# A change to a kernel

A Trainium2 kernel in raw Bass. Each change is traced through the code before it is run; then its result is given, and at the end why.

## The inputs

From the reference program:

~~~python
kernel_name = 'mk_prb_d1_jaxref_r8_79e585'
~~~

The reference program's inputs, by name, type and shape:

~~~text
L0_attn_X: float32 [2, 1024, 128]
L0_attn_Wq: float32 [16, 128, 128]
L0_attn_bq: float32 [16, 128]
L0_attn_Wk: float32 [16, 128, 128]
L0_attn_bk: float32 [16, 128]
L0_attn_Wv: float32 [16, 128, 64]
L0_attn_bv: float32 [16, 64]
L0_attn_Wo: float32 [1024, 128]
L0_attn_bo: float32 [128]
L0_attn_gamma: float32 [128]
L0_attn_beta: float32 [128]
L0_attn_lam: float32 []
L0_ffn_alpha: float32 []
L0_ffn_w_gate: float32 [128, 8]
L0_ffn_b_gate: float32 [8]
L0_ffn_W1m: float32 [128, 512]
L0_ffn_b1m: float32 [512]
L0_ffn_W2m: float32 [512, 128]
L0_ffn_b2m: float32 [128]
L0_ffn_W1e: float32 [8, 128, 512]
L0_ffn_b1e: float32 [8, 512]
L0_ffn_W2e: float32 [8, 512, 128]
L0_ffn_b2e: float32 [8, 128]
~~~

## The kernel

This version passes the check below.

~~~python
from contextlib import ExitStack
import concourse.bass as bass
from concourse import mybir
F32 = mybir.dt.float32
F32R = mybir.dt.float32r
U32 = mybir.dt.uint32
ALU = mybir.AluOpType
ACT = mybir.ActivationFunctionType
AX = mybir.AxisListType
P = 128
B, S, E = 2, 1024, 128
H, D = 16, 64
TOK = B * S
NT = TOK // P
TB = S // P
IT = B * H
STEPS = IT * TB
QB = 4
KC = S // P
HID, NEXP, TOPK = 512, 8, 2
HC = HID // P
SETS = 1 + B * TOPK
LAG = 3
BANK = 512
UNITS = B * (1 + TOPK) * HC
SET_STEPS = 3 + 2 * SETS + 4 * B
OUT_LAG = 4
SQRT_AT = 5
BODY = 2 * TB
PROJ_AT = (2, 6)
SPLIT_W_AT = 7
W_COLS = 5 * D
LN_EPS = 1e-5
OUT_SCALE = 0.2
QK_SCALE = 0.125
def build(nc, X, Wq, bq, Wk, bk, Wv, bv, Wo, bo, gamma, beta, lam,
          alpha, w_gate, b_gate, W1m, b1m, W2m, b2m, W1e, b1e, W2e, b2e, out):
    v_scratch = nc.dram_tensor("v_scratch", (NT, P, H * D), F32, kind="Internal").ap()
    gate_scratch = nc.dram_tensor("gate_scratch", (1, B * TOPK), F32, kind="Internal").ap()
    with ExitStack() as ctx:
        def sb(name, cols, dt=F32):
            return ctx.enter_context(nc.sbuf_tensor(name, [P, cols], dt))
        def sem(name):
            return ctx.enter_context(nc.semaphore(name))
        x_all = sb("x_all", NT * E)
        x3 = x_all[:, :].rearrange("p (t e) -> p t e", e=E)
        xT_hi = sb("xT_hi", TOK, F32R)
        xT_lo = sb("xT_lo", TOK, F32R)
        y_acc = sb("y_acc", NT * E)
        y3 = y_acc[:, :].rearrange("p (t e) -> p t e", e=E)
        wo_dup = sb("wo_dup", H * E)
        wo3 = wo_dup[:, :].rearrange("p (h e) -> p h e", e=E)
        work = sb("work", 4096)
        pt = sb("pt", 8192)
        q_hi, q_lo = sb("q_hi", 2 * S, F32R), sb("q_lo", 2 * S, F32R)
        qx_hi, qx_lo = sb("qx_hi", 2 * S, F32R), sb("qx_lo", 2 * S, F32R)
        k_hi, k_lo = sb("k_hi", 2 * S, F32R), sb("k_lo", 2 * S, F32R)
        v_h = sb("v_h", 2 * KC * D)
        p_mix = sb("p_mix", 4 * S)
        o_t = sb("o_t", 2 * BANK)
        ident = sb("ident", P)
        w1_raw = sb("w1_raw", SETS * HID)
        w2 = sb("w2", SETS * HC * E)
        wqk_raw = sb("wqk_raw", W_COLS)
        wqk_hi = sb("wqk_hi", W_COLS, F32R)
        wqk_lo = sb("wqk_lo", W_COLS, F32R)
        qk_bias = sb("qk_bias", 6 * H)
        bq_in, bk_in, bkx_in = (qk_bias[:, i * H:(i + 1) * H] for i in range(3))
        bias_of = qk_bias[:, 3 * H:6 * H]
        b1_col = sb("b1_col", SETS * HC)
        b2_bc = sb("b2_bc", SETS * E)
        gb_bc = sb("gb_bc", 3 * E)
        small = sb("small", 256)
        top_idx = sb("top_idx", 8, U32)
        sum_x, mean_x, var_x = (small[:, i * NT:(i + 1) * NT] for i in range(3))
        std_x, rstd_x, tmp_x = (small[:, i * NT:(i + 1) * NT] for i in range(3, 6))
        rowsum = small[:, 96:100]
        mean_tok = small[:, 100:102]
        lam_neg = small[:, 102:103]
        a_mix = small[:, 103:104]
        a_rest = small[:, 104:105]
        coef = small[:, 105:105 + SETS]
        gates = small[:, 116:120]
        logit, prob = small[0:B, 120:128], small[0:B, 128:136]
        lg_max, lg_sum = small[0:B, 136:137], small[0:B, 137:138]
        top8 = small[0:B, 138:146]
        gate_w = small[0:B, 146:148]
        bg_bc = small[0:B, 148:156]
        neg_max = small[:, 160:164]
        l_sum = small[:, 164:172]
        l1_neg = small[:, 172:176]
        l_inv = small[:, 176:176 + 32]
        wg = small[:, 208:216]
        lam_in = small[:, 216:217]
        al_in = small[:, 217:218]
        bias_now = [small[:, 236 + 3 * i:239 + 3 * i] for i in range(2)]
        zero, eighth = small[:, 242:243], small[:, 243:244]
        e2_buf = work[:, :]
        pt4 = pt[:, :].rearrange("p (n c q) -> p n c q", n=2, c=KC)
        vh4 = v_h[:, :].rearrange("p (n c d) -> p n c d", n=2, c=KC)
        bv_bc = o_t[:, :]
        wv_raw = w1_raw[:, 0:H * D]
        wv_hi, wv_lo = k_hi[:, S:S + H * D], k_lo[:, S:S + H * D]
        v_st = pt[:, :].rearrange("p (t n) -> p t n", t=TB)
        w1_hi, w1_lo = ([t[i // 2][:, i % 2 * HID:(i % 2 + 1) * HID] for i in range(SETS)]
                        for t in ((q_hi, qx_hi, k_hi), (q_lo, qx_lo, k_lo)))
        hidden = [pt[:, i * S:(i + 1) * S] for i in range(4)]
        y_sq = pt[:, 4 * S:6 * S].rearrange("p (t e) -> p t e", e=E)
        w1r3 = w1_raw[:, :].rearrange("p (s n) -> p s n", s=SETS)
        w24 = w2[:, :].rearrange("p (s c e) -> p s c e", s=SETS, c=HC)
        ps = ctx.enter_context(nc.psum_tensor("ps", [P, 8 * BANK], F32))
        slot = [ps[:, i * S:(i + 1) * S] for i in range(3)]
        pt_ps = ps[:, 6 * BANK:7 * BANK]
        o_ps = ps[:, 7 * BANK:8 * BANK]
        x_loaded = [sem(f"x_loaded{b}") for b in range(B)]
        small_loaded, bias_loaded = sem("small_loaded"), sem("bias_loaded")
        wv_loaded, wo_loaded, experts_loaded = sem("wv_loaded"), sem("wo_loaded"), sem("experts_loaded")
        id_ready, ln_step, sqrt_done = sem("id_ready"), sem("ln_step"), sem("sqrt_done")
        xn_ready, xt_ps, xt_hi, xt_lo = sem("xn_ready"), sem("xt_ps"), sem("xt_hi"), sem("xt_lo")
        wv_split, v_mm, v_evac = sem("wv_split"), sem("v_mm"), sem("v_evac")
        v_stored = [sem(f"v_stored{i}") for i in range(TB)]
        route, route_mm, route_act = sem("route"), sem("route_mm"), sem("route_act")
        gates_out, gates_in, set_step = sem("gates_out"), sem("gates_in"), sem("set_step")
        bias_table, bias_ready = sem("bias_table"), sem("bias_ready")
        w_loaded, w_split, proj_mm = sem("w_loaded"), sem("w_split"), sem("proj_mm")
        hi_done, lo_done, q_crossed = sem("hi_done"), sem("lo_done"), sem("q_crossed")
        v_loaded = [sem(f"v_loaded{i}") for i in range(2)]
        s_ready, max_done, exp_done = sem("s_ready"), sem("max_done"), sem("exp_done")
        recip_done = sem("recip_done")
        scaled, mix_done = sem("scaled"), sem("mix_done")
        pt_ready, pt_evac = sem("pt_ready"), sem("pt_evac")
        pv_done, o_evac, y_mm, y_evac = sem("pv_done"), sem("o_evac"), sem("y_mm"), sem("y_evac")
        w1_split, h_mm = sem("w1_split"), sem("h_mm")
        h_done, out_mm, f_out = sem("h_done"), sem("out_mm"), sem("f_out")
        y_started, lny, lny_sqrt = sem("y_started"), sem("lny"), sem("lny_sqrt")
        stored = sem("stored")
        def after(eng, s, count):
            if not isinstance(count, int) or count > 0:
                eng.wait_ge(s, count)
        def now(g, k, lag=0):
            return not isinstance(g, int) or 0 <= g * BODY + k - lag < STEPS
        def attention(eng, step, lag, beside=None):
            for k in range(BODY):
                step(0, k)
            with eng.Fori(1, STEPS // BODY - 1) as g:
                for k in range(BODY):
                    step(g, k)
            for k in range(BODY):
                step(STEPS // BODY - 1, k)
            for k in range(lag):
                step(STEPS // BODY, k)
                if beside:
                    beside(k)
        TILES = []
        for k in range(BODY):
            TILES += [(k, 0), (k, 1)] + [(k, "proj")] * (k % TB in PROJ_AT)
        SLOT = {tile: n % 3 for n, tile in enumerate(TILES)}
        assert len(TILES) % 3 == 0
        def slot_free(g, tile):
            n = TILES.index(tile) - 3
            g, (k, what) = (g, TILES[n]) if n >= 0 else (g - 1, TILES[n])
            if isinstance(g, int) and (g < 0 or (what == "proj" and not now(g, k, -TB))):
                return None
            if what == "proj":
                return lo_done, 2 * (2 * g + k // TB) + 3 + PROJ_AT.index(k % TB)
            return exp_done, 2 * (g * BODY + k) + what + 1
        block = ctx.enter_context(nc.Block())
        @block.sync
        def _(sp):
            xv = X.rearrange("b (t p) e -> p (b t) e", p=P)
            for b in range(B):
                sp.dma_start(x3[:, b * TB:(b + 1) * TB, :], xv[:, b * TB:(b + 1) * TB, :]).then_inc(x_loaded[b], 16)
            sp.dma_start(wv_raw.rearrange("p (h d) -> p h d", h=H), Wv.rearrange("h e d -> e h d"))\
                .then_inc(wv_loaded, 16)
            sp.dma_start(bv_bc, bv.rearrange("h d -> (h d)").partition_broadcast(P)).then_inc(bias_loaded, 16)
            for i, v in enumerate((gamma, beta, bo)):
                sp.dma_start(gb_bc[:, i * E:(i + 1) * E], v.partition_broadcast(P)).then_inc(bias_loaded, 16)
            for half in range(2):
                sp.dma_start(wo3[half * D:(half + 1) * D, :, :], Wo.rearrange("(h d) e -> d h e", d=D))\
                    .then_inc(wo_loaded, 16)
            def load_set(s_, w1, b1, w2_, b2):
                sp.dma_start(w1r3[:, s_, :], w1).then_inc(experts_loaded, 16)
                sp.dma_start(w24[:, s_, :, :], w2_.rearrange("(c p) e -> p c e", p=P)).then_inc(experts_loaded, 16)
                sp.dma_start(b1_col[:, s_ * HC:(s_ + 1) * HC], b1).then_inc(experts_loaded, 16)
                sp.dma_start(b2_bc[:, s_ * E:(s_ + 1) * E], b2.partition_broadcast(P)).then_inc(experts_loaded, 16)
            sp.wait_ge(wv_split, 2)
            load_set(0, W1m, b1m, W2m, b2m)
            def cross_q(par):
                cols = slice(par * S, (par + 1) * S)
                for part, crossed in ((q_hi, qx_hi), (q_lo, qx_lo)):
                    for half in range(2):
                        sp.dma_start(crossed[half * D:(half + 1) * D, cols].bitcast(F32),
                                     part[(1 - half) * D:(2 - half) * D, cols].bitcast(F32)).then_inc(q_crossed, 16)
            def load_v(b, h, par):
                sp.dma_start(v_h[:, par * KC * D:(par + 1) * KC * D].rearrange("p (c d) -> p c d", d=D),
                             v_scratch.rearrange("(b c) p (h d) -> b h p c d", b=B, d=D)
                             [bass.ds(b, 1), bass.ds(h, 1), :, :, :].rearrange("o u p c d -> (o u p) c d"))\
                    .then_inc(v_loaded[par], 16)
            def load_w(h):
                for col, src, cols in ((0, Wk, P), (P, Wk, D), (P + D, Wq, P)):
                    sp.dma_start(wqk_raw[:, col:col + cols],
                                 src[bass.ds(h, 1), :, 0:cols].rearrange("o e c -> (o e) c")).then_inc(w_loaded, 16)
            sp.wait_ge(lo_done, 1)
            cross_q(0)
            sp.wait_ge(w_split, 3)
            load_w(1)
            for i in range(NT):
                sp.wait_ge(v_evac, 2 * i + 2)
                sp.dma_start(v_scratch[i, :, :], v_st[:, i % TB, :]).then_inc(v_stored[i % TB], 16)
            sp.wait_ge(w_split, 6)
            load_w(2)
            sp.wait_ge(route, 14)
            sp.dma_start(gate_scratch.rearrange("o (b k) -> (o b) k", b=B), gate_w).then_inc(gates_out, 16)
            for b in range(B):
                for c in range(TOPK):
                    e = sp.value_load(top_idx[b:b + 1, c:c + 1], min_val=0, max_val=NEXP - 1)
                    load_set(1 + TOPK * b + c, W1e[bass.ds(e, 1), :, :].rearrange("o a n -> (o a) n"),
                             b1e[bass.ds(e, 1), :, :].rearrange("o p c -> (o p) c"),
                             W2e[bass.ds(e, 1), :, :].rearrange("o n e -> (o n) e"),
                             b2e[bass.ds(e, 1), :].rearrange("o n -> (o n)"))
            sp.wait_ge(gates_out, 16)
            sp.dma_start(gates, gate_scratch.rearrange("o n -> (o n)").partition_broadcast(P))\
                .then_inc(gates_in, 16)
            for v in v_stored:
                sp.wait_ge(v, 16 * B)
            load_v(0, 0, 0)
            def prepare(b, n, par):
                h, next_h = n - b * H, (n + 2) % H if isinstance(n, int) else n + 2 - b * H
                sp.wait_ge(lo_done, 2 * n + 1)
                cross_q(par)
                after(sp, pv_done, 2 * n - 2)
                load_v(b, h, par)
                if isinstance(n, int) and n + 2 >= IT:
                    return
                sp.wait_ge(w_split, 3 * n + 6)
                load_w(next_h)
            prepare(0, 1, 1)
            for b in range(B):
                with sp.Fori(b * H // 2 + (b == 0), (b + 1) * H // 2 - 1) as g:
                    for par in range(2):
                        prepare(b, 2 * g + par, par)
                for par in range(2):
                    prepare(b, (b + 1) * H - 2 + par, par)
            ov = out.rearrange("b (t p) e -> p (b t) e", p=P)
            for i in range(NT // 4):
                sp.wait_ge(f_out, i + 1)
                sp.dma_start(ov[:, 4 * i:4 * i + 4, :], y3[:, 4 * i:4 * i + 4, :]).then_inc(stored, 16)
            sp.wait_ge(stored, 16 * NT // 4)
        @block.gpsimd
        def _(pool):
            pool.memset(ident[:, :], 0.0).then_inc(id_ready, 1)
            pool.wait_ge(id_ready, 1)
            pool.affine_select(out=ident[:, :], in_=ident[:, :], compare_op=ALU.not_equal, fill=1.0,
                               base=0, pattern=[[-1, P]], channel_multiplier=1).then_inc(id_ready, 1)
            pool.dma_start(wg, w_gate).then_inc(small_loaded, 16)
            pool.dma_start(bg_bc, b_gate.partition_broadcast(B)).then_inc(small_loaded, 16)
            pool.dma_start(lam_in, lam.partition_broadcast(P)).then_inc(small_loaded, 16)
            pool.dma_start(al_in, alpha.partition_broadcast(P)).then_inc(small_loaded, 16)
            pool.memset(zero, 0.0).then_inc(id_ready, 1)
            pool.memset(eighth, QK_SCALE).then_inc(id_ready, 1)
            pool.wait_ge(wv_loaded, 16)
            pool.tensor_copy(wv_hi, wv_raw).then_inc(wv_split, 1)
            pool.wait_ge(wv_split, 1)
            pool.tensor_tensor(wv_lo, wv_raw, wv_hi.bitcast(F32), ALU.subtract).then_inc(wv_split, 1)
            def split_w(n):
                pool.wait_ge(w_loaded, 48 * (n + 1))
                pool.tensor_tensor(wqk_raw[:, 3 * D:], wqk_raw[:, 3 * D:], eighth.to_broadcast([P, P]), ALU.mult)\
                    .then_inc(w_split, 1)
                after(pool, proj_mm, 2 * n)
                pool.wait_ge(w_split, 3 * n + 1)
                pool.tensor_tensor(wqk_hi[:, :], wqk_raw[:, :], zero.to_broadcast([P, W_COLS]), ALU.subtract)\
                    .then_inc(w_split, 1)
                pool.wait_ge(w_split, 3 * n + 2)
                pool.tensor_tensor(wqk_lo[:, :], wqk_raw[:, :], wqk_hi[:, :].bitcast(F32), ALU.subtract)\
                    .then_inc(w_split, 1)
            def start_y():
                pool.wait_ge(bias_loaded, 128)
                pool.tensor_copy(y3, gb_bc[:, 2 * E:3 * E].unsqueeze(1).to_broadcast([P, NT, E]))\
                    .then_inc(y_started, 1)
            bias = b2_bc[:, :].rearrange("p (s e) -> p s e", s=SETS)
            def set_weights():
                pool.wait_ge(gates_in, 16)
                pool.tensor_scalar(coef[:, 1:SETS], gates, a_rest, None, ALU.mult).then_inc(set_step, 1)
                pool.tensor_copy(coef[:, 0:1], a_mix).then_inc(set_step, 1)
                pool.wait_ge(set_step, 2)
                pool.tensor_scalar(gb_bc[:, 0:2 * E], gb_bc[:, 0:2 * E], OUT_SCALE, None, ALU.mult)\
                    .then_inc(set_step, 1)
                pool.wait_ge(experts_loaded, 64 * SETS)
                for s_ in range(SETS):
                    pool.tensor_scalar(bias[:, s_, :], bias[:, s_, :], coef[:, s_:s_ + 1], None, ALU.mult)\
                        .then_inc(set_step, 1)
            def add_biases(b):
                done = 3 + SETS + 4 * b
                first = bias[:, 1 + TOPK * b, :]
                for v in (bias[:, 2 + TOPK * b, :], bias[:, 0, :], gb_bc[:, E:2 * E]):
                    pool.wait_ge(set_step, done)
                    pool.tensor_tensor(first, first, v, ALU.add).then_inc(set_step, 1)
                    done += 1
                pool.wait_ge(set_step, done)
                xb = x3[:, b * TB:(b + 1) * TB, :]
                pool.tensor_tensor(xb, xb, first.unsqueeze(1).to_broadcast([P, TB, E]), ALU.add)\
                    .then_inc(set_step, 1)
            def scale_w2(s_):
                part = w2[:, s_ * HC * E:(s_ + 1) * HC * E]
                pool.tensor_scalar(part, part, coef[:, s_:s_ + 1], None, ALU.mult).then_inc(set_step, 1)
            pool.wait_ge(id_ready, 4)
            split_w(0)
            start_y()
            split_w(1)
            def step(g, k):
                n, km = g * BODY + k, (k - 1) % BODY
                if now(g, k, 1):
                    e1 = p_mix[:, km % 4 * S:(km % 4 + 1) * S]
                    e2 = e2_buf[:, km % 4 * S:(km % 4 + 1) * S]
                    pool.wait_ge(recip_done, 2 * n)
                    pool.tensor_scalar(e2, e2, l_inv[:, 2 * km + 1:2 * km + 2], l1_neg[:, km % 4:km % 4 + 1],
                                       ALU.mult, ALU.mult).then_inc(scaled, 1)
                    pool.wait_ge(scaled, n)
                    pool.tensor_tensor(e1, e1, e2, ALU.add).then_inc(mix_done, 1)
                if k % TB == SPLIT_W_AT and now(g, k, -2 * TB):
                    split_w(g * 2 + k // TB + 2)
                if isinstance(g, int) and g == 0:
                    if k == 6:
                        set_weights()
                    if 7 <= k < 7 + B:
                        add_biases(k - 7)
                    if 7 + B <= k < 7 + B + SETS:
                        scale_w2(k - 7 - B)
                s_ = k - TB - 1
                if isinstance(g, int) and g == STEPS // BODY - 1 and 0 <= s_ < SETS:
                    pool.wait_ge(s_ready, 2 * TB * (IT - 1))
                    pool.tensor_tensor(w1_hi[s_], w1r3[:, s_, :], zero.to_broadcast([P, HID]), ALU.subtract)\
                        .then_inc(w1_split, 1)
                    pool.wait_ge(w1_split, 2 * s_ + 1)
                    pool.tensor_tensor(w1_lo[s_], w1r3[:, s_, :], w1_hi[s_].bitcast(F32), ALU.subtract)\
                        .then_inc(w1_split, 1)
            for n in range(STEPS + 1):
                step(n // BODY, n % BODY)
        @block.tensor
        def _(pe):
            pe.wait_ge(id_ready, 2)
            def turn_x(b):
                pe.wait_ge(xn_ready, b + 1)
                for i in range(b * TB, (b + 1) * TB):
                    mm = pe.transpose(ps[:, i * P:(i + 1) * P], p_mix[:, i * E:(i + 1) * E], ident[:, :])
                    if i % 4 == 3:
                        mm.then_inc(xt_ps, 1)
            def proj(n, w, into):
                t0 = n // H * S
                pe.wait_ge(w_split, 3 * n + 3)
                for j, (wt, a) in enumerate(((wqk_hi, xT_hi), (wqk_lo, xT_hi), (wqk_hi, xT_lo))):
                    for half in range(2):
                        col = half * D if w else 3 * D
                        mm = pe.matmul(into[:, half * BANK:(half + 1) * BANK], wt[:, col:col + P],
                                       a[:, bass.ds(t0 + half * BANK, BANK)], start=j == 0, stop=j == 2)
                mm.then_inc(proj_mm, 1)
            turn_x(0)
            pe.wait_ge(xt_lo, 2)
            proj(0, 0, slot[0])
            proj(0, 1, slot[2])
            turn_x(1)
            pe.wait_ge(wv_split, 2)
            for i in range(NT):
                for hv in range(2):
                    u = 2 * i + hv
                    bank = 4 + (u + 2) % 4
                    if u == 2:
                        pe.wait_ge(lo_done, 2)
                    if u % 8 == 0:
                        pe.wait_ge(xt_lo, i // 4 + 1)
                    if u == 10:
                        pe.wait_ge(route, 2)
                        pe.wait_ge(small_loaded, 64)
                        pe.matmul(ps[0:B, 2 * BANK:2 * BANK + NEXP], mean_tok, wg, start=True, stop=True)\
                            .then_inc(route_mm, 1)
                    after(pe, v_evac, u - 3)
                    for j, (a, w) in enumerate(((xT_hi, wv_hi), (xT_lo, wv_hi), (xT_hi, wv_lo))):
                        mm = pe.matmul(ps[:, bank * BANK:(bank + 1) * BANK], a[:, i * P:(i + 1) * P],
                                       w[:, hv * BANK:(hv + 1) * BANK], start=j == 0, stop=j == 2)
                    mm.then_inc(v_mm, 1)
            pe.wait_ge(v_evac, 2 * NT)
            def scores(g, k, s):
                tile = (k, s)
                free = slot_free(g, tile)
                if free:
                    pe.wait_ge(*free)
                q0, k0 = k // TB * S + (k % TB) * P, k // TB * S
                for t, (a, ax, b) in enumerate(((q_hi, qx_hi, k_hi), (q_lo, qx_lo, k_hi), (q_hi, qx_hi, k_lo))):
                    for half in range(2):
                        r = (s + half) % 2
                        rows = slice(r * D, (r + 1) * D)
                        mm = pe.matmul(slot[SLOT[tile]][:, half * BANK:(half + 1) * BANK],
                                       (ax if half else a)[rows, q0:q0 + P],
                                       b[rows, k0 + half * BANK:k0 + (half + 1) * BANK], start=t == 0, stop=t == 2)
                mm.then_inc(s_ready, 1)
            def turn(g, k, half):
                n = g * BODY + k - LAG
                if half == 0:
                    pe.wait_ge(mix_done, n + 1)
                after(pe, pt_evac, 2 * n + half)
                pe.nop(nofuse=True)
                rows = slice(half * D, (half + 1) * D)
                for c in range(KC):
                    col = (k - LAG) % 4 * S + c * P
                    mm = pe.transpose(pt_ps[:, c * D:(c + 1) * D], p_mix[rows, col:col + P], ident[rows, rows])
                mm.then_inc(pt_ready, 1)
            def pv(g, kb, c0):
                blk = g * (BODY // QB) + kb
                if c0 == 0:
                    pe.wait_ge(pt_evac, 2 * QB * (blk + 1))
                    after(pe, y_evac, blk)
                    if kb % 2 == 0:
                        pe.wait_ge(v_loaded[kb // 2], 16 * (g + 1))
                for c in (c0, c0 + 1):
                    half = c % 2
                    mm = pe.matmul(o_ps[half * D:(half + 1) * D, :], vh4[:, (kb // 2) % 2, c, :],
                                   pt4[:, kb % 2, c, :], start=c < 2, stop=c >= KC - 2,
                                   skip_group_check=True)
                if c0 == KC - 2:
                    mm.then_inc(pv_done, 1)
            def out_proj(g, kb):
                head = (g * 2 + kb // 2 - 1) % H
                pe.wait_ge(o_evac, g * (BODY // QB) + kb - 1)
                for t in range(QB):
                    col = (kb % 2) * BANK + t * P
                    mm = pe.matmul(o_ps[:, t * E:(t + 1) * E], o_t[:, col:col + P],
                                   wo_dup[:, bass.ds(head * E, E)], start=True, stop=True, skip_group_check=True)
                mm.then_inc(y_mm, 1)
            def step(g, k):
                kb, j = divmod(k, QB)
                if now(g, k):
                    if k % TB == 0:
                        pe.wait_ge(lo_done, 2 * (g * 2 + k // TB) + 2)
                        pe.wait_ge(q_crossed, 64 * (g * 2 + k // TB + 1))
                    scores(g, k, 0)
                    if j != 2:
                        scores(g, k, 1)
                if now(g, k, LAG):
                    turn(g, k, 0)
                if j == 2 and now(g, k):
                    scores(g, k, 1)
                back = 1 if j == 3 else 2
                if j in (3, 0) and now(g, k - j, back * QB):
                    pv(g, kb - back, 0 if j == 3 else 4)
                    pv(g, kb - back, 2 if j == 3 else 6)
                if j == 1 and now(g, k - j, 2 * QB):
                    out_proj(g, kb)
                if k % TB in PROJ_AT and now(g, k, -TB):
                    free = slot_free(g, (k, "proj"))
                    if free:
                        pe.wait_ge(*free)
                    proj(g * 2 + k // TB + 1, PROJ_AT.index(k % TB), slot[SLOT[k, "proj"]])
                if now(g, k, LAG):
                    turn(g, k, 1)
            def hidden_mm(u):
                b, i = divmod(u, (1 + TOPK) * HC)
                f, c = divmod(i, HC)
                set_ = 0 if f == 0 else TOPK * b + f
                after(pe, h_done, u - 2)
                for j, (w, a) in enumerate(((w1_hi, xT_hi), (w1_lo, xT_hi), (w1_hi, xT_lo))):
                    for half in range(2):
                        t0 = b * S + half * BANK
                        mm = pe.matmul(slot[u % 3][:, half * BANK:(half + 1) * BANK],
                                       w[set_][:, c * P:(c + 1) * P],
                                       a[:, t0:t0 + BANK], start=j == 0, stop=j == 2)
                mm.then_inc(h_mm, 1)
            def output_mm(u):
                b, i = divmod(u, (1 + TOPK) * HC)
                f, c = divmod(i, HC)
                pe.wait_ge(h_done, u + 1)
                if i == 0:
                    after(pe, f_out, 2 * b)
                for t in range(TB):
                    out_ps = ps[:, 6 * BANK + t * E:6 * BANK + (t + 1) * E]
                    mm = pe.matmul(out_ps, hidden[u % 4][:, t * P:(t + 1) * P],
                                   w24[:, 0 if f == 0 else TOPK * b + f, c, :],
                                   start=i == 0 and t % 4 == 0, stop=i == (1 + TOPK) * HC - 1,
                                   skip_group_check=True)
                mm.then_inc(out_mm, 1)
            def start_hidden(k):
                if k == 1:
                    pe.wait_ge(exp_done, 2 * STEPS)
                    pe.wait_ge(w1_split, 2 * SETS)
                if 1 <= k <= OUT_LAG:
                    hidden_mm(k - 1)
            pe.wait_ge(wo_loaded, 32)
            attention(pe, step, QB + 3, start_hidden)
            switch = UNITS // B + OUT_LAG
            for u in range(OUT_LAG, UNITS + OUT_LAG):
                if u < UNITS and u != switch + 1:
                    hidden_mm(u)
                if u == switch:
                    hidden_mm(u + 1)
                if u == OUT_LAG:
                    pe.wait_ge(y_evac, STEPS // QB)
                    pe.wait_ge(set_step, SET_STEPS)
                if u >= OUT_LAG:
                    output_mm(u - OUT_LAG)
        @block.scalar
        def _(act):
            act.dma_start(bq_in, bq).then_inc(bias_loaded, 16)
            act.dma_start(bk_in, bk).then_inc(bias_loaded, 16)
            for half in range(2):
                act.dma_start(bkx_in[half * D:(half + 1) * D, :], bk[(1 - half) * D:(2 - half) * D, :])\
                    .then_inc(bias_loaded, 16)
            for col, src, cols in ((0, Wk, P), (P, Wk, D), (P + D, Wq, P)):
                act.dma_start(wqk_raw[:, col:col + cols], src[0, :, 0:cols]).then_inc(w_loaded, 16)
            def high_x(i):
                act.wait_ge(xt_ps, i + 1)
                act.activation(xT_hi[:, i * BANK:(i + 1) * BANK], ps[:, i * BANK:(i + 1) * BANK], ACT.Copy,
                               accum_out=rowsum[:, i:i + 1]).then_inc(xt_hi, 1)
            for b in range(B):
                act.wait_ge(ln_step, 10 * b + 6)
                act.activation(std_x[:, b * TB:(b + 1) * TB], var_x[:, b * TB:(b + 1) * TB], ACT.Sqrt)\
                    .then_inc(sqrt_done, 1)
                if b == 0:
                    high_x(0)
                    high_x(1)
            act.wait_ge(bias_loaded, 128)
            bias3 = bias_of.rearrange("p (h w) -> p h w", w=3)
            act.mul(bias3[:, :, 0], bq_in, QK_SCALE).then_inc(bias_table, 1)
            act.activation(bias3[:, :, 1], bk_in, ACT.Copy).then_inc(bias_table, 1)
            act.activation(bias3[:, :, 2], bkx_in, ACT.Copy).then_inc(bias_table, 1)
            act.wait_ge(bias_table, 3)
            def next_bias(n, par):
                act.activation(bias_now[par], bias_of[:, bass.ds(n % H * 3, 3)], ACT.Copy).then_inc(bias_ready, 1)
            def high_part(n, par, w, tile):
                act.wait_ge(bias_ready, n + 1)
                act.wait_ge(proj_mm, 2 * n + 1 + w)
                if w == 0:
                    act.activation(q_hi[:, par * S:(par + 1) * S], tile, ACT.Identity, bias=bias_now[par][:, 0:1],
                                   scale=1.0).then_inc(hi_done, 1)
                else:
                    for half in range(2):
                        hi = act.activation(k_hi[:, par * S + half * BANK:par * S + (half + 1) * BANK],
                                            tile[:, half * BANK:(half + 1) * BANK], ACT.Identity,
                                            bias=bias_now[par][:, 1 + half:2 + half], scale=1.0)
                    hi.then_inc(hi_done, 1)
            next_bias(0, 0)
            high_part(0, 0, 0, slot[0])
            high_part(0, 0, 1, slot[2])
            high_x(2)
            high_x(3)
            act.wait_ge(route, 5)
            act.activation(prob, logit, ACT.Exp, bias=lg_max, scale=1.0, accum_out=lg_sum).then_inc(route_act, 1)
            def exps(g, k, s):
                n = g * BODY + k
                act.wait_ge(max_done, 2 * n + s + 1)
                if s == 0:
                    after(act, pt_ready, 2 * (n - 3))
                else:
                    after(act, mix_done, n - 3)
                m, l = (k % 2) * 2 + s, (k % 4) * 2 + s
                act.activation((p_mix, e2_buf)[s][:, k % 4 * S:(k % 4 + 1) * S], slot[SLOT[k, s]], ACT.Exp,
                               bias=neg_max[:, m:m + 1], scale=1.0, accum_out=l_sum[:, l:l + 1])\
                    .then_inc(exp_done, 1)
            def evac_pt(g, k, half):
                kb, j = divmod(k - LAG, QB)
                if half == 0 and isinstance(g, int) and g * BODY + k == LAG:
                    for v in v_stored:
                        act.wait_ge(v, 16 * B)
                if half == 0 and j == 0:
                    after(act, pv_done, g * (BODY // QB) + kb - 1)
                act.wait_ge(pt_ready, 2 * (g * BODY + k - LAG) + half + 1)
                act.activation(pt4[:, kb % 2, :, j * P + half * D:j * P + (half + 1) * D],
                               pt_ps.rearrange("p (c q) -> p c q", c=KC), ACT.Copy).then_inc(pt_evac, 1)
            def step(g, k):
                p = k - 1
                if p % TB in PROJ_AT and now(g, p, -TB):
                    high_part(g * 2 + p // TB + 1, (p // TB + 1) % 2, PROJ_AT.index(p % TB),
                              slot[SLOT[p, "proj"]])
                if now(g, k, LAG):
                    evac_pt(g, k, 0)
                if now(g, k):
                    exps(g, k, 0)
                if k % TB in PROJ_AT and now(g, k):
                    exps(g, k, 1)
                if now(g, k, LAG):
                    evac_pt(g, k, 1)
                if k % TB not in PROJ_AT and now(g, k):
                    exps(g, k, 1)
                n, par = g * 2 + k // TB + 1, (k // TB + 1) % 2
                if k % TB == 0 and now(g, k, -TB):
                    next_bias(n, par)
            def gelu(u):
                if u == SQRT_AT:
                    act.wait_ge(lny, 10)
                    act.activation(std_x, var_x, ACT.Sqrt).then_inc(lny_sqrt, 1)
                b, i = divmod(u, (1 + TOPK) * HC)
                f, c = divmod(i, HC)
                col = (0 if f == 0 else TOPK * b + f) * HC + c
                act.wait_ge(h_mm, u + 1)
                after(act, out_mm, u - 3)
                act.activation(hidden[u % 4], slot[u % 3], ACT.Gelu_apprx_tanh, bias=b1_col[:, col:col + 1],
                               scale=1.0).then_inc(h_done, 1)
            def start_gelu(k):
                if k == 2:
                    act.wait_ge(set_step, SET_STEPS)
                if 2 <= k <= 4:
                    gelu(k - 2)
            attention(act, step, QB + 3, start_gelu)
            for u in range(3, UNITS):
                gelu(u)
        @block.vector
        def _(dve):
            xn3 = p_mix[:, 0:2 * S].rearrange("p (t e) -> p t e", e=E)
            sq3 = work[:, 0:S].rearrange("p (t e) -> p t e", e=E)
            def inv_std(t, s, base):
                dve.reciprocal(rstd_x[:, t], std_x[:, t]).then_inc(s, 1)
                dve.wait_ge(s, base + 1)
                dve.tensor_tensor(tmp_x[:, t], rstd_x[:, t], rstd_x[:, t], ALU.mult).then_inc(s, 1)
                dve.wait_ge(s, base + 2)
                dve.scalar_tensor_tensor(out=tmp_x[:, t], in0=tmp_x[:, t], scalar=-0.5, in1=var_x[:, t],
                                         op0=ALU.mult, op1=ALU.mult).then_inc(s, 1)
                dve.wait_ge(s, base + 3)
                dve.scalar_tensor_tensor(out=rstd_x[:, t], in0=tmp_x[:, t], scalar=1.5, in1=rstd_x[:, t],
                                         op0=ALU.add, op1=ALU.mult).then_inc(s, 1)
            def low_x(i):
                dve.wait_ge(xt_hi, i + 1)
                dve.tensor_tensor(xT_lo[:, i * BANK:(i + 1) * BANK], ps[:, i * BANK:(i + 1) * BANK],
                                  xT_hi[:, i * BANK:(i + 1) * BANK].bitcast(F32), ALU.subtract).then_inc(xt_lo, 1)
            for b in range(B):
                t = slice(b * TB, (b + 1) * TB)
                o = 10 * b
                dve.wait_ge(x_loaded[b], 16)
                dve.tensor_reduce(sum_x[:, t], x3[:, t, :], AX.X, ALU.add).then_inc(ln_step, 1)
                dve.wait_ge(ln_step, o + 1)
                dve.tensor_scalar(mean_x[:, t], sum_x[:, t], 1.0 / E, None, ALU.mult).then_inc(ln_step, 1)
                dve.wait_ge(ln_step, o + 2)
                dve.tensor_tensor(xn3[:, t, :], x3[:, t, :],
                                  mean_x[:, t].unsqueeze(2).to_broadcast([P, TB, E]), ALU.subtract)\
                    .then_inc(ln_step, 1)
                dve.wait_ge(ln_step, o + 3)
                dve.tensor_tensor(sq3, xn3[:, t, :], xn3[:, t, :], ALU.mult).then_inc(ln_step, 1)
                dve.wait_ge(ln_step, o + 4)
                dve.tensor_reduce(sum_x[:, t], sq3, AX.X, ALU.add).then_inc(ln_step, 1)
                dve.wait_ge(ln_step, o + 5)
                dve.tensor_scalar(var_x[:, t], sum_x[:, t], 1.0 / E, LN_EPS, ALU.mult, ALU.add)\
                    .then_inc(ln_step, 1)
                if b == 1:
                    low_x(0)
                    low_x(1)
                dve.wait_ge(sqrt_done, b + 1)
                inv_std(t, ln_step, o + 6)
                dve.wait_ge(ln_step, o + 10)
                dve.tensor_tensor(xn3[:, t, :], xn3[:, t, :],
                                  rstd_x[:, t].unsqueeze(2).to_broadcast([P, TB, E]), ALU.mult)\
                    .then_inc(xn_ready, 1)
            def low_part(n, par, w, tile):
                dve.wait_ge(hi_done, 2 * n + 1 + w)
                if w == 0:
                    cols = slice(par * S, (par + 1) * S)
                    dve.scalar_tensor_tensor(out=q_lo[:, cols], in0=tile, scalar=bias_now[par][:, 0:1],
                                             in1=q_hi[:, cols].bitcast(F32), op0=ALU.add, op1=ALU.subtract)\
                        .then_inc(lo_done, 1)
                else:
                    for half in range(2):
                        cols = slice(par * S + half * BANK, par * S + (half + 1) * BANK)
                        lo = dve.scalar_tensor_tensor(out=k_lo[:, cols], in0=tile[:, half * BANK:(half + 1) * BANK],
                                                      scalar=bias_now[par][:, 1 + half:2 + half],
                                                      in1=k_hi[:, cols].bitcast(F32), op0=ALU.add, op1=ALU.subtract)
                    lo.then_inc(lo_done, 1)
            def evac_v(first, end):
                for u in range(first, end):
                    i, hv = divmod(u, 2)
                    bank = 4 + (u + 2) % 4
                    dve.wait_ge(v_mm, u + 1)
                    if hv == 0:
                        after(dve, v_stored[i % TB], 16 * (i // TB))
                    dve.tensor_tensor(v_st[:, i % TB, hv * BANK:(hv + 1) * BANK],
                                      ps[:, bank * BANK:(bank + 1) * BANK],
                                      bv_bc[:, hv * BANK:(hv + 1) * BANK], ALU.add).then_inc(v_evac, 1)
            low_part(0, 0, 0, slot[0])
            low_part(0, 0, 1, slot[2])
            low_x(2)
            low_x(3)
            dve.tensor_tensor(mean_tok, rowsum[:, 0:4:2], rowsum[:, 1:4:2], ALU.add).then_inc(route, 1)
            dve.wait_ge(route, 1)
            dve.tensor_scalar(mean_tok, mean_tok, 1.0 / S, None, ALU.mult).then_inc(route, 1)
            dve.wait_ge(bias_loaded, 128)
            evac_v(0, 8)
            dve.wait_ge(route_mm, 1)
            dve.tensor_tensor(logit, ps[0:B, 2 * BANK:2 * BANK + NEXP], bg_bc, ALU.add).then_inc(route, 1)
            dve.wait_ge(route, 3)
            dve.tensor_reduce(lg_max, logit, AX.X, ALU.max, negate=True).then_inc(route, 1)
            dve.tensor_scalar(a_mix, al_in, 0.1, 1.0, ALU.max, ALU.min).then_inc(route, 1)
            evac_v(8, 16)
            dve.wait_ge(route_act, 1)
            dve.reciprocal(lg_sum, lg_sum).then_inc(route, 1)
            dve.wait_ge(route, 6)
            dve.tensor_scalar(prob, prob, lg_sum, None, ALU.mult).then_inc(route, 1)
            dve.wait_ge(route, 7)
            dve.max(top8, prob).then_inc(route, 1)
            dve.wait_ge(route, 8)
            dve.max_index(top_idx[0:B, :], top8, prob).then_inc(route, 1)
            dve.tensor_tensor(lg_sum, top8[:, 0:1], top8[:, 1:2], ALU.add).then_inc(route, 1)
            dve.wait_ge(route, 10)
            dve.reciprocal(lg_sum, lg_sum).then_inc(route, 1)
            dve.wait_ge(route, 11)
            dve.tensor_scalar(gate_w, top8[:, 0:TOPK], lg_sum, None, ALU.mult).then_inc(route, 1)
            dve.tensor_scalar(lam_neg, lam_in, -1.0, None, ALU.mult).then_inc(route, 1)
            dve.tensor_scalar(a_rest, a_mix, -1.0, 1.0, ALU.mult, ALU.add).then_inc(route, 1)
            evac_v(16, 2 * NT)
            def row_max(g, k, s):
                m = (k % 2) * 2 + s
                dve.wait_ge(s_ready, 2 * (g * BODY + k) + s + 1)
                dve.tensor_reduce(neg_max[:, m:m + 1], slot[SLOT[k, s]], AX.X, ALU.max, negate=True)\
                    .then_inc(max_done, 1)
            def add_y(g, kb):
                if isinstance(g, int) and g == 0 and kb == 2:
                    dve.wait_ge(y_started, 1)
                dve.wait_ge(y_mm, g * (BODY // QB) + kb - 1)
                tile0 = (g * 2 + kb // 2 - 1) // H * TB + (kb % 2) * QB
                for t in range(QB):
                    tile = y_acc[:, bass.ds((tile0 + t) * E, E)]
                    r1 = (((kb - 2) * QB + t) % BODY) * 2
                    add = dve.scalar_tensor_tensor(out=tile, in0=o_ps[:, t * E:(t + 1) * E],
                                                   scalar=l_inv[:, r1:r1 + 1], in1=tile,
                                                   op0=ALU.mult, op1=ALU.add)
                add.then_inc(y_evac, 1)
            def step(g, k):
                kb, j = divmod(k, QB)
                m, km = g * BODY + k - 1, (k - 1) % BODY
                l, r, e = (km % 4) * 2, km * 2, km % 4
                def inv_sums():
                    dve.wait_ge(exp_done, 2 * m + 2)
                    after(dve, scaled, m - 3)
                    dve.reciprocal(l_inv[:, r:r + 2], l_sum[:, l:l + 2]).then_inc(recip_done, 1)
                    dve.tensor_scalar(l1_neg[:, e:e + 1], l_sum[:, l:l + 1], lam_neg, None, ALU.mult)\
                        .then_inc(recip_done, 1)
                if j == 3 and now(g, k, 1):
                    inv_sums()
                if now(g, k):
                    row_max(g, k, 0)
                if j == 2 and now(g, k, 1):
                    inv_sums()
                p = k - 1
                if p % TB in PROJ_AT and now(g, p, -TB):
                    low_part(g * 2 + p // TB + 1, (p // TB + 1) % 2, PROJ_AT.index(p % TB),
                             slot[SLOT[p, "proj"]])
                if now(g, k):
                    row_max(g, k, 1)
                if j < 2 and now(g, k, 1):
                    inv_sums()
                if j == 0 and now(g, k - j, 2 * QB):
                    dve.wait_ge(pv_done, g * (BODY // QB) + kb - 1)
                    dve.tensor_copy(o_t[:, (kb % 2) * BANK:(kb % 2 + 1) * BANK], o_ps).then_inc(o_evac, 1)
                if j == 1 and now(g, k - j, 2 * QB):
                    add_y(g, kb)
            def norm_y(part):
                half = part % 2
                tiles = slice(half * TB, (half + 1) * TB)
                yb = y3[:, tiles, :]
                def over_tokens(v):
                    return v[:, tiles].unsqueeze(2).to_broadcast([P, TB, E])
                if part in (0, 1):
                    dve.wait_ge(y_evac, STEPS // QB)
                    dve.tensor_reduce(sum_x[:, tiles], yb, AX.X, ALU.add).then_inc(lny, 1)
                    if half:
                        dve.wait_ge(lny, 2)
                        dve.tensor_scalar(mean_x, sum_x, 1.0 / E, None, ALU.mult).then_inc(lny, 1)
                elif part in (2, 3):
                    dve.wait_ge(lny, 3)
                    dve.tensor_tensor(yb, yb, over_tokens(mean_x), ALU.subtract).then_inc(lny, 1)
                elif part in (4, 5):
                    dve.wait_ge(lny, 4 + half)
                    dve.tensor_tensor(y_sq[:, tiles, :], yb, yb, ALU.mult).then_inc(lny, 1)
                elif part in (6, 7):
                    dve.wait_ge(lny, 6 + half)
                    dve.tensor_reduce(sum_x[:, tiles], y_sq[:, tiles, :], AX.X, ALU.add).then_inc(lny, 1)
                    if half:
                        dve.wait_ge(lny, 9)
                        dve.tensor_scalar(var_x, sum_x, 1.0 / E, LN_EPS, ALU.mult, ALU.add).then_inc(lny, 1)
            def finish_y(part):
                if part == 0:
                    dve.wait_ge(lny_sqrt, 1)
                    inv_std(slice(0, NT), lny, 10)
                elif part <= 3 * B:
                    b, what = divmod(part - 1, 3)
                    tiles = slice(b * TB, (b + 1) * TB)
                    yb = y3[:, tiles, :]
                    other = (rstd_x[:, tiles].unsqueeze(2).to_broadcast([P, TB, E]),
                             gb_bc[:, 0:E].unsqueeze(1).to_broadcast([P, TB, E]), x3[:, tiles, :])[what]
                    dve.wait_ge(lny, 13 + part)
                    dve.tensor_tensor(yb, yb, other, (ALU.mult, ALU.mult, ALU.add)[what]).then_inc(lny, 1)
            def sum_up(b):
                dve.wait_ge(lny, 17 + 3 * b)
                dve.wait_ge(out_mm, (b + 1) * UNITS // B)
                for quad in range(2):
                    bank = ps[:, (6 + quad) * BANK:(7 + quad) * BANK]
                    part = y_acc[:, (2 * b + quad) * BANK:(2 * b + quad + 1) * BANK]
                    dve.tensor_tensor(part, part, bank, ALU.add).then_inc(f_out, 1)
            attention(dve, step, QB + 3)
            for part in range(9):
                norm_y(part)
            for part in range(3 * B + 1):
                finish_y(part)
            for b in range(B):
                sum_up(b)
_INS = ["L0_attn_X", "L0_attn_Wq", "L0_attn_bq", "L0_attn_Wk", "L0_attn_bk", "L0_attn_Wv", "L0_attn_bv",
        "L0_attn_Wo", "L0_attn_bo", "L0_attn_gamma", "L0_attn_beta", "L0_attn_lam", "L0_ffn_alpha",
        "L0_ffn_w_gate", "L0_ffn_b_gate", "L0_ffn_W1m", "L0_ffn_b1m", "L0_ffn_W2m", "L0_ffn_b2m",
        "L0_ffn_W1e", "L0_ffn_b1e", "L0_ffn_W2e", "L0_ffn_b2e"]
def kernel(**inputs):
    import numpy as np
    import concourse.bacc as bacc
    from concourse.bass_utils import run_bass_kernel_spmd
    nc = bacc.Bacc("TRN2", target_bir_lowering=False, num_devices=1)
    arrays, args = {}, []
    for name in _INS:
        a = np.asarray(inputs[name])
        if name in ("L0_attn_bq", "L0_attn_bk"):
            a = a.T
        elif name in ("L0_ffn_b1m", "L0_ffn_b1e"):
            a = np.swapaxes(a.reshape(a.shape[:-1] + (HC, P)), -1, -2)
        a = np.ascontiguousarray(a)
        arrays[f"in_{name}"] = a
        args.append(nc.dram_tensor(f"in_{name}", a.shape, mybir.dt.from_np(a.dtype), kind="ExternalInput").ap())
    args.append(nc.dram_tensor("out", (B, S, E), F32, kind="ExternalOutput").ap())
    build(nc, *args)
    r = run_bass_kernel_spmd(nc, [arrays], core_ids=[0])
    return r.results[0]["out"]
~~~

## The check

Each version is built for the chip and then run in the instruction-level simulator with its race detector on. The run must end, and the outputs must be finite and agree with the reference within bounds. A version can fail by a data race, a semaphore race, a deadlock, NaN or inf, wrong values, a read of memory that it has not written, or a refusal by the build. The simulator fills memory that was never written with NaN and refuses most reads of bytes that still belong to an earlier tile.

## Change 1, to the kernel above

~~~diff
--- before.py
+++ after.py
@@ -123,6 +123,7 @@
         gates_out, gates_in, set_step = sem("gates_out"), sem("gates_in"), sem("set_step")
         bias_table, bias_ready = sem("bias_table"), sem("bias_ready")
         w_loaded, w_split, proj_mm = sem("w_loaded"), sem("w_split"), sem("proj_mm")
+        proj_half = sem("proj_half")
         hi_done, lo_done, q_crossed = sem("hi_done"), sem("lo_done"), sem("q_crossed")
         v_loaded = [sem(f"v_loaded{i}") for i in range(2)]
         s_ready, max_done, exp_done = sem("s_ready"), sem("max_done"), sem("exp_done")
@@ -345,19 +346,29 @@
                     mm = pe.transpose(ps[:, i * P:(i + 1) * P], p_mix[:, i * E:(i + 1) * E], ident[:, :])
                     if i % 4 == 3:
                         mm.then_inc(xt_ps, 1)
-            def proj(n, w, into):
-                t0 = n // H * S
+            def proj(n, batch, w, into, swap):
+                t0 = batch * S
                 pe.wait_ge(w_split, 3 * n + 3)
+                if swap:
+                    pe.wait_ge(proj_half, 2 * n + w + 1)
                 for j, (wt, a) in enumerate(((wqk_hi, xT_hi), (wqk_lo, xT_hi), (wqk_hi, xT_lo))):
                     for half in range(2):
+                        r = (half + swap) % 2
+                        rows = slice(r * D, (r + 1) * D)
                         col = half * D if w else 3 * D
-                        mm = pe.matmul(into[:, half * BANK:(half + 1) * BANK], wt[:, col:col + P],
-                                       a[:, bass.ds(t0 + half * BANK, BANK)], start=j == 0, stop=j == 2)
+                        mm = pe.matmul(into[:, half * BANK:(half + 1) * BANK], wt[rows, col:col + P],
+                                       a[rows, t0 + half * BANK:t0 + (half + 1) * BANK],
+                                       start=(j, swap) == (0, 0), stop=(j, swap) == (2, 1))
+                if not swap:
+                    mm.then_inc(proj_half, 1)
+                    return
                 mm.then_inc(proj_mm, 1)
             turn_x(0)
             pe.wait_ge(xt_lo, 2)
-            proj(0, 0, slot[0])
-            proj(0, 1, slot[2])
+            proj(0, 0, 0, slot[0], 0)
+            proj(0, 0, 1, slot[2], 0)
+            proj(0, 0, 0, slot[0], 1)
+            proj(0, 0, 1, slot[2], 1)
             turn_x(1)
             pe.wait_ge(wv_split, 2)
             for i in range(NT):
@@ -426,7 +437,7 @@
                     mm = pe.matmul(o_ps[:, t * E:(t + 1) * E], o_t[:, col:col + P],
                                    wo_dup[:, bass.ds(head * E, E)], start=True, stop=True, skip_group_check=True)
                 mm.then_inc(y_mm, 1)
-            def step(g, k):
+            def step(g, k, batch=None):
                 kb, j = divmod(k, QB)
                 if now(g, k):
                     if k % TB == 0:
@@ -449,9 +460,11 @@
                     free = slot_free(g, (k, "proj"))
                     if free:
                         pe.wait_ge(*free)
-                    proj(g * 2 + k // TB + 1, PROJ_AT.index(k % TB), slot[SLOT[k, "proj"]])
+                    proj(g * 2 + k // TB + 1, (g * 2 + k // TB + 1) // H if batch is None else batch, PROJ_AT.index(k % TB), slot[SLOT[k, "proj"]], 0)
                 if now(g, k, LAG):
                     turn(g, k, 1)
+                if k % TB in PROJ_AT and now(g, k, -TB):
+                    proj(g * 2 + k // TB + 1, (g * 2 + k // TB + 1) // H if batch is None else batch, PROJ_AT.index(k % TB), slot[SLOT[k, "proj"]], 1)
             def hidden_mm(u):
                 b, i = divmod(u, (1 + TOPK) * HC)
                 f, c = divmod(i, HC)
@@ -484,7 +497,22 @@
                 if 1 <= k <= OUT_LAG:
                     hidden_mm(k - 1)
             pe.wait_ge(wo_loaded, 32)
-            attention(pe, step, QB + 3, start_hidden)
+            mid = IT // B // 2 - 1
+            for k in range(BODY):
+                step(0, k)
+            with pe.Fori(1, mid) as g:
+                for k in range(BODY):
+                    step(g, k, 0)
+            for k in range(BODY):
+                step(mid, k)
+            with pe.Fori(mid + 1, STEPS // BODY - 1) as g:
+                for k in range(BODY):
+                    step(g, k, 1)
+            for k in range(BODY):
+                step(STEPS // BODY - 1, k)
+            for k in range(QB + 3):
+                step(STEPS // BODY, k)
+                start_hidden(k)
             switch = UNITS // B + OUT_LAG
             for u in range(OUT_LAG, UNITS + OUT_LAG):
                 if u < UNITS and u != switch + 1:
~~~

### Trace

**Step 1. Inventory of the diff.**
- Hunk 1 adds one semaphore, `proj_half`.
- Hunk 2 rewrites `proj`. The 128-row contraction becomes two passes of 64 rows, chosen by `swap`. The batch becomes a Python argument, and `start`/`stop` span both passes. The first pass increments `proj_half`, the second `proj_mm`. The start-up calls use slot[0] (banks 0, 1) and slot[2] (banks 4, 5).
- Hunk 3 gives `step` a `batch` argument.
- Hunk 4 runs pass 0 where `proj` stood and pass 1 after `turn(g, k, 1)` (bank 6).
- Hunk 5 replaces `attention(pe, ...)` by peeled steps around two loops, with `mid = IT // B // 2 - 1`.

**Step 2. Arithmetic of the two passes.** Does each output bank still receive all 128 rows for all three products?
- In pass 0, half 0 has r = 0 (rows 0-63) and half 1 has r = 1 (rows 64-127).
- In pass 1, `r = (half + swap) % 2` gives rows 64-127 to half 0 and rows 0-63 to half 1.
- Every bank thus takes j = 0, 1, 2 over both row halves, six matmuls in all.
- The columns are unchanged: `col = half * D if w else 3 * D`, width 128, reaching at most 320 = W_COLS.
- Both operands carry the same `rows`, starting at partition 0 or 64, which are legal row-tile positions. The output is 128 partitions by 512 fp32 columns, exactly one bank.

`scores` already issues F32R matmuls of this K = 64 form. The sums agree with the old ones up to order.

**Step 3. Accumulation flags.** `start=(j, swap) == (0, 0)` is true once per bank, on the first matmul there. `stop=(j, swap) == (2, 1)` is true on the last.

Could anything clear the written-bits between the passes? At start-up, pass 0 on slot[0] is followed by pass 0 on slot[2], then pass 1 on each: banks 0, 1 against 4, 5. In the steady state only `turn(g, k, 1)` lies between, and its transposes write `pt_ps`, bank 6. By the Trainium skill's PSUM page, a first matmul clears only its own 2 KiB bank in the quadrants it writes. No slot reaches bank 6, since slot[2] ends at bank 5. The partial sums survive.

**Step 4. Different row tiles in one bank.** The Trainium skill's PSUM page warns that two TensorE writes from different row tiles into one bank and quadrant can collide. Bank A of the slot gets rows 0-63 in pass 0 and rows 64-127 in pass 1.
- Inside a pass, bank A always uses one row tile and bank B the other, so concurrent tiles hit different banks.
- Between the passes stands `pe.wait_ge(proj_half, 2 * n + w + 1)`.
- The increment sits on the last matmul of pass 0 (j = 2, half = 1). The skill's TensorE page has matmuls starting and completing in program order, so bank A's last pass-0 write is complete too.

Is the count right? Increments come in the order (0,0), (0,1), (1,0), (1,1)…, so (n, w) is number 2n + w + 1. At start-up the waits are for 1 and 2. For n = 1 they are 3 at k = 2 and 4 at k = 6; for n = 16 they are 33 and 34; for n = 31 they are 63 and 64. Each wait asks for exactly its own pass 0, never a later one, and no other engine increments the semaphore. The collision question is closed by that wait.

**Step 5. Consumers of the slot.** Can ScalarE read the slot half finished? `high_part` waits `proj_mm, 2 * n + 1 + w`. The line `mm.then_inc(proj_mm, 1)` is reached only with swap = 1, since pass 0 returns earlier. At start-up, slot[0]'s pass 1 makes it 1 and slot[2]'s pass 1 makes it 2, matching `high_part(0, 0, 0, slot[0])` and `high_part(0, 0, 1, slot[2])`. GpSimd's overwrite of wqk_hi waits `after(pool, proj_mm, 2 * n)`, which likewise means both passes of both projections have finished reading.

Can the next tile enter the slot early? It waits on `lo_done` through `slot_free`, and `low_part` waits `hi_done`, hence `proj_mm`. Pass 0 itself still follows `pe.wait_ge(*free)`, and no `scores` call falls between the passes in either k = 2 or k = 6.

**Step 6. Start-up banks.** `turn_x(0)` wrote banks 0, 1. `pe.wait_ge(xt_lo, 2)` means VectorE has read both, and each `low_x` waits on `xt_hi`, so ScalarE has read them too. Then `turn_x(1)` uses banks 2, 3. The first value matmuls take banks 6, 7, and bank 4 is taken only at u = 2 after `lo_done` 2. Nothing overlaps the delayed pass 1.

**Step 7. Could delaying pass 1 form a cycle?** Take g = 1, k = 2, n = 18 in steps. `turn(1, 2, 1)` handles turn index 15 and waits `pt_evac` 31. That comes from ScalarE's `evac_pt(1, 2, 0)`, early in its step 2, which waits `pt_ready` 31 from `turn(1, 2, 0)`, already issued. ScalarE's wait for this projection stands in its step 3, later. Its other step-2 work needs row maxima of `scores(1, 2, 0)` and `scores(1, 2, 1)`, both issued before pass 0. VectorE's `low_part` is also in step 3. The same ordering holds at k = 6, whose consumers are in step 7. For g = 0, k = 2, `now(0, 2, LAG)` is false, so the passes are adjacent and the `proj_half` wait alone separates them. No engine that `turn` needs is waiting for pass 1.

**Step 8. Loop split and batches.** IT = 32 and B = 2, so mid = 7; STEPS // BODY = 16.
- Static g = 0 has n = 1, 2, and `n // H` gives batch 0.
- `pe.Fori(1, mid)` covers g = 1..6, n = 3..14, batch 0.
- Static g = 7 has n = 15 (batch 0) and n = 16 (batch 1), computed per call.
- The second loop covers g = 8..14, n = 17..30, batch 1.
- Static g = 15 has only n = 31, because `now(15, k, -TB)` needs k < 8; batch 1.

The slice `a[rows, t0 + half * BANK:...]` ends at 2048 = TOK for batch 1, in bounds. Every g from 0 to 15 runs once, so the loops on the other engines meet the same totals.

In peeled g = 7, `slot_free` reaches back to g = 6 with integers, and `now(6, ...)` holds. `bass.ds(head * E, E)` with an integer head is the form already used for g = 0 and g = 15.

The tail runs `step(16, k)` and `start_hidden(k)` for k = 0..6, as `attention` did with lag QB + 3. In it `now(16, k, -TB)` is false, so no projection runs.

**Step 9. Remaining places.** `proj_half` is one more semaphore in the printed list. No buffer grows. The xT halves for batch 1 are complete: the value phase waits `xt_lo` 4 before its last tiles. `turn` reads p_mix and ident, neither touched by `proj`. How the group check treats a group continued from another row tile is not printed; nothing shown forbids it.

**Step 10. Weighing.** No count, bank or index disagrees. The riskiest new access is pass 1 writing bank A from the other row tile, closed by `pe.wait_ge(proj_half, 2 * n + w + 1)` together with in-order matmul completion. The forecast is a pass, with small doubt left for the group check.

Verdict before the run: it passes the check (chance of passing: 88 in 100).

### Result

The version passed the check. It also gave the right result on a Trainium2 chip.

## Why change 1 passed

A near version failed with a data race:

~~~text
PsumBankConflict: PSUM bank conflict (core 0): PE WRITE(ps) and the earlier PE WRITE(ps) both use PSUM bank 0, partitions 0-31, and nothing orders them: the earlier instruction is PE instruction #9 and engine PE is only synchronized with PE instructions through #8. PSUM collision: two Tensor Engine matmuls from different row tiles (stationary operands at SBUF partitions 0 and 64, tiling mode 64x128) write the same PSUM bank quadrant (partitions 0-127 and 0-127) without ordering. The PE array runs different row tiles of one tiling mode concurrently; on trn2 this is NRT error 1004 (PSUM_COLLISION) at 4 or more fp32 columns per matmul and silently wrong sums at 1-2 columns.
[cut]
~~~

From that version to this one (the hunks that bear on the fault; one other is left out):

~~~diff
--- before.py
+++ after.py
@@ -125,4 +124,5 @@
         bias_table, bias_ready = sem("bias_table"), sem("bias_ready")
         w_loaded, w_split, proj_mm = sem("w_loaded"), sem("w_split"), sem("proj_mm")
+        proj_half = sem("proj_half")
         hi_done, lo_done, q_crossed = sem("hi_done"), sem("lo_done"), sem("q_crossed")
         v_loaded = [sem(f"v_loaded{i}") for i in range(2)]
@@ -347,9 +347,11 @@
                     if i % 4 == 3:
                         mm.then_inc(xt_ps, 1)
-            def proj(n, batch, w, into):
+            def proj(n, batch, w, into, swap):
                 t0 = batch * S
                 pe.wait_ge(w_split, 3 * n + 3)
+                if swap:
+                    pe.wait_ge(proj_half, 2 * n + w + 1)
                 for j, (wt, a) in enumerate(((wqk_hi, xT_hi), (wqk_lo, xT_hi), (wqk_hi, xT_lo))):
-                    for swap, half in itertools.product(range(2), range(2)):
+                    for half in range(2):
                         r = (half + swap) % 2
                         rows = slice(r * D, (r + 1) * D)
@@ -358,9 +360,14 @@
                                        a[rows, t0 + half * BANK:t0 + (half + 1) * BANK],
                                        start=(j, swap) == (0, 0), stop=(j, swap) == (2, 1))
+                if not swap:
+                    mm.then_inc(proj_half, 1)
+                    return
                 mm.then_inc(proj_mm, 1)
             turn_x(0)
             pe.wait_ge(xt_lo, 2)
-            proj(0, 0, 0, slot[0])
-            proj(0, 0, 1, slot[2])
+            proj(0, 0, 0, slot[0], 0)
+            proj(0, 0, 1, slot[2], 0)
+            proj(0, 0, 0, slot[0], 1)
+            proj(0, 0, 1, slot[2], 1)
             turn_x(1)
             pe.wait_ge(wv_split, 2)
@@ -454,7 +461,9 @@
                     if free:
                         pe.wait_ge(*free)
-                    proj(g * 2 + k // TB + 1, (g * 2 + k // TB + 1) // H if batch is None else batch, PROJ_AT.index(k % TB), slot[SLOT[k, "proj"]])
+                    proj(g * 2 + k // TB + 1, (g * 2 + k // TB + 1) // H if batch is None else batch, PROJ_AT.index(k % TB), slot[SLOT[k, "proj"]], 0)
                 if now(g, k, LAG):
                     turn(g, k, 1)
+                if k % TB in PROJ_AT and now(g, k, -TB):
+                    proj(g * 2 + k // TB + 1, (g * 2 + k // TB + 1) // H if batch is None else batch, PROJ_AT.index(k % TB), slot[SLOT[k, "proj"]], 1)
             def hidden_mm(u):
                 b, i = divmod(u, (1 + TOPK) * HC)
~~~

The easiest place to break is the second half of each contraction. Each slot bank receives rows 0-63 in one pass and rows 64-127 in the other, so it is written from two row tiles.

The rule is on the PSUM page of the Trainium skill and in the message: different row tiles may not write one bank at the same time, and software must order them.

In the near version, `for swap, half in itertools.product(range(2), range(2))` puts both row tiles into one bank within each `j`, with no wait between them. The message names bank 0, operands at partitions 0 and 64, mode 64x128, and PE instruction #9 unordered. The pair is likely the `swap` 0 and `swap` 1 writes of half 0 in the first `proj`, since slot[0] holds bank 0.

Here a pass keeps one row tile per bank. `mm.then_inc(proj_half, 1)` stands on the last matmul of pass 0, and `pe.wait_ge(proj_half, 2 * n + w + 1)` precedes pass 1. Matmuls complete in program order (skill, TensorE page), so that increment covers every earlier pass-0 write. The flags `(j, swap) == (0, 0)` and `(2, 1)` keep one accumulation group per bank, and only pass 1 raises `proj_mm`.

The trace in hindsight. The forecast was right. Step 4 decided it: it asked about two row tiles in one bank and closed the question with the `proj_half` wait, which is the order that the near version lacks. Recounted: the waits are 1 and 2 for n = 0, 3 and 4 for n = 1, 33 and 34 for n = 16, 63 and 64 for n = 31. `turn(1, 2, 1)` waits for `pt_evac` 31. The pipelined loops give n = 3..14 and 17..30. Step 9 left the group check open as not printed; the pass settles that it accepts a group continued from another row tile.

To carry over. When a contraction is split by rows so that one PSUM bank is written from two row tiles of one tiling mode, check that an explicit drain, or a wait (direct, or through another engine that has waited) on a semaphore raised by the last matmul of the first pass or by a later one, stands before the second pass writes that bank, and that the count waited for covers that very pass.
